# A change to a kernel

A Trainium2 kernel in raw Bass. Each change is traced through the code before it is run; then its result is given, and at the end why.

## The inputs

The reference program's inputs, by name, type and shape:

~~~text
L0_attn_x: float32 [8, 1024, 128]
L0_attn_cos: float32 [256, 128]
L0_attn_sin: float32 [256, 128]
L0_attn_Wq: float32 [128, 1024]
L0_attn_Wk: float32 [128, 3072]
L0_attn_Wv: float32 [128, 3072]
L0_attn_Wb: float32 [128, 24]
L0_attn_Wa: float32 [128, 8]
L0_attn_A_log: float32 [8]
L0_attn_dt_bias: float32 [8]
L0_attn_conv_q: float32 [1024, 4]
L0_attn_conv_k: float32 [3072, 4]
L0_attn_conv_v: float32 [3072, 4]
L0_attn_Wg: float32 [128, 1024]
L0_attn_rms_weight: float32 [128]
L0_attn_Wo: float32 [1024, 128]
L0_ffn_centroids: float32 [8, 128]
L0_ffn_Wp: float32 [128, 128]
L0_ffn_bp: float32 [128]
L0_ffn_W1: float32 [8, 128, 512]
L0_ffn_b1: float32 [8, 512]
L0_ffn_W2: float32 [8, 512, 128]
L0_ffn_b2: float32 [8, 128]
~~~

## The kernel

This version passes the check below. Parts that the changes do not touch are left out, as marked.

~~~python
from contextlib import ExitStack
import concourse.bass as bass
from concourse import mybir
ALU = mybir.AluOpType
ACT = mybir.ActivationFunctionType
AX = mybir.AxisListType
F32 = mybir.dt.float32
F32R = mybir.dt.float32r
P = 128
NB, NT = 8, 1024
NHEAD = 8
NHH = 3
TAPS = 4
HALO = TAPS - 1
CT = 32
R = CT * NHH
LH = 4
NL = NHEAD // LH
NSC = NB * NT // P
CPS = P // CT
NCH = NSC * CPS
TILES = NHEAD * (1 + 2 * NHH)
TPS = TILES // CPS
# ... lines 24 to 30 stand in the diff
def groups(k, act=None):
    return sum(act is None or (g in ON_ACT) == act for s in STAGES[:k] for g in s)
NA, ND = groups(NST, True), groups(NST, False)
EPS_L2 = 1e-6
EPS_RMS = 1e-5
EPS_LN = 1e-5
NE, FF = 8, 512
FC = NE * FF // P
FT = 512
FQ = FT // P
MAX_NORM = 0.95
def need(eng, sem, value):
    if isinstance(value, int) and value <= 0:
        return
    eng.wait_ge(sem, value)
def known(value, low, high):
    return not isinstance(value, int) or low <= value < high
def over(ap, shape, axis):
    return ap.unsqueeze(axis).broadcast_to(shape)
# ... lines 50 to 57 left out
def attn_consts():
# ... lines 59 to 62 left out
    after = (k[:, None] > tok[None, :]).astype(np.float32)
# ... lines 64 to 74 left out
    ident = np.eye(P, dtype=np.float32)
# ... lines 76 to 82 left out
C_ID, C_AFTER, C_UPTO, C_EARLY, C_FIRST = 0, P, 2 * P, 3 * P, 4 * P
# ... lines 84 to 88 left out
def attention_part(nc, x, Wq, Wk, Wv, Wb, Wa, A_log, dt_bias, conv_q, conv_k, conv_v, Wg, rms_weight, Wo,
                   consts, x1):
    ctx = ExitStack()
    with ctx:
        def sb(name, shape, dt=F32):
            return ctx.enter_context(nc.sbuf_tensor(name, shape, dt))
# ... lines 95 to 98 left out
        def sems(name, n=NL):
            return [sem(f"{name}{k}") for k in range(n)]
        xf = x.rearrange("b t d -> (b t) d")
        C = sb("C", [P, C_ALL])
        ident = C[:, C_ID:C_ID + P]
        after = C[R:P, C_AFTER:C_AFTER + R]
# ... lines 105 to 112 left out
        WG = sb("WG", [P, NHEAD * P])
# ... lines 114 to 120 left out
        ones = sb("ones", [P, P])
        BETA = sb("BETA", [P, NCH, NHEAD])
        TAIL = sb("TAIL", [P, NCH, NHEAD])
        HEADD = sb("HEADD", [P, NCH, NHEAD])
        WHOLE = sb("WHOLE", [P, NCH, NHEAD])
        G = TAIL
        pctx = ExitStack()
        with pctx:
# ... lines 129 to 136 left out
            Y = psb("Y", [P, NCH, NHEAD])
# ... lines 138 to 151 left out
            with nc.Block() as block:
                @block.sync
                def _(sp):
# ... lines 155 to 167 left out
                    sp.dma_start(WG[:, :], Wg).then_inc(w_in, 16)
# ... lines 169 to 178 left out
                def _(pool):
                    pool.memset(WALL[:, :, :], 0.0).then_inc(wz, 1)
                    pool.memset(ones[:, :], 1.0).then_inc(wz, 1)
# ... lines 182 to 209 left out
                def _(act):
                    act.wait_ge(w_in, 16 * NW)
                    act.activation(AEXP[:, :], AEXP[:, :], ACT.Exp).then_inc(ta, 1)
                    with act.Fori(0, NLOAD // 2) as t:
                        for b in range(2):
                            n = 2 * t + b
                            act.wait_ge(xlt_ps, n + 1)
                            act.activation(XLT[:, b], PXT[:, b], ACT.Copy).then_inc(xlt_sb, 1)
                            act.wait_ge(raw_sb, n + 1)
                            act.activation(BETA[:, bass.ds(n * 16, 16), :], RAW[:, b, :, 0:NHEAD], ACT.Tanh, scale=0.5).then_inc(bt_sb, 1)
                    act.wait_ge(tv, 1)
                    act.activation(flat(U_), flat(U_), ACT.Exp, scale=-1.0).then_inc(ta, 1)
                    for k in range(12):
                        to = (HEADD, TAIL, WHOLE)[k % 3]
                        m = R if k % 3 == 1 else P
                        act.wait_ge(tab_ps, k + 1)
                        act.activation(flat(to)[0:m, 512 * (k // 3):512 * (k // 3) + 512], PTB[0:m, k % 2], ACT.Exp).then_inc(tab_sb, 1)
                @block.vector
                def _(dve):
                    dve.wait_ge(w_in, 16 * NW)
                    def load(t):
                        for b in range(2):
# ... lines 232 to 236 left out
                            dve.tensor_tensor(Y[:, bass.ds(n * 16, 16), :], RAW[:, b, :, NHEAD:2 * NHEAD],
                                              over(DTB[:, :], [P, 16, NHEAD], 1), ALU.add).then_inc(aw_sb, 1)
# ... lines 239 to 245 left out
                    dve.tensor_scalar(z2, u, 2.0, None, ALU.add).then_inc(tv, 1)
# ... lines 247 to 254 left out
                    for s, c in enumerate((13, 11, 9, 7, 5, 3)):
                        dve.wait_ge(tv, 6 + s)
                        dve.scalar_tensor_tensor(g, g, 1.0 / c, z2, ALU.add, ALU.mult).then_inc(tv, 1)
                    dve.wait_ge(tv, 12)
                    dve.scalar_tensor_tensor(g, g, 1.0, z, ALU.add, ALU.mult).then_inc(prep, 1)
                    dve.tensor_scalar(y, y, 0.0, None, ALU.max).then_inc(prep, 1)
                    dve.wait_ge(prep, 2)
                    dve.scalar_tensor_tensor(g, g, 2.0, y, ALU.mult, ALU.add).then_inc(prep, 1)
                    dve.tensor_scalar(AEXP[:, :], AEXP[:, :], -1.0, None, ALU.mult).then_inc(prep, 1)
                    dve.wait_ge(prep, 4)
                    dve.tensor_tensor(G[:, :, :], G[:, :, :], over(AEXP[:, :], [P, NCH, NHEAD], 1), ALU.mult).then_inc(tv, 1)
                    dve.wait_ge(tv, 13)
                    firsts = G[R:R + 1, 0:NCH:NT // CT, :]
                    dve.tensor_scalar(firsts, firsts, -30000.0, None, ALU.add).then_inc(tv, 2)
                    dve.wait_ge(bt_sb, NLOAD)
                    dve.tensor_scalar(flat(BETA), flat(BETA), 1.0, None, ALU.add).then_inc(prep, 1)
                    dve.tensor_scalar(WO[:, :, :], WO[:, :, :], rms[:, 0:1], None, ALU.mult)
                    dve.wait_ge(prep, 5)
                    dve.wait_ge(tab_sb, 12)
                    dve.tensor_scalar(flat(HEADD), flat(HEADD), sign, None, ALU.mult)
                    dve.tensor_tensor(flat(TAIL)[0:R], flat(TAIL)[0:R], flat(BETA)[0:R], ALU.mult).then_inc(prep, 1)
                    dve.wait_ge(prep, 6)
        XR = sb("XR", [P, 2, P])
        XRES = sb("XRES", [P, 2, P])
        XT = sb("XT", [P, 2, HALO + P])
# ... lines 280 to 286 stand in the diff
        R2 = sb("R2", [P, NL, LH])
        S1 = sb("S1", [P, NL, LH])
# ... lines 289 to 295 stand in the diff
        VP = sb("VP", [P, NL, 2, LH, P])
        UM = [sb(f"UM{m}", [R, NL, LH, R], F32R) for m in range(3)]
        Y1, YA, YB, XB, VB = (sb(name, [R, NL, LH, R], F32R) for name in ("Y1", "YA", "YB", "XB", "VB"))
        IDR = sb("IDR", [R, R], F32R)
        YF = sb("YF", [R, NL, LH, R])
        BZ = sb("BZ", [P, NL, LH, P])
        S = sb("S", [P, NHEAD, P])
        GSIL = sb("GSIL", [P, 2, NHEAD, P])
        SSO = sb("SSO", [P, NHEAD])
        FA = sb("FA", [P, NHEAD])
        FB = sb("FB", [P, NHEAD])
        OG = sb("OG", [P, NHEAD, P])
        OGT = sb("OGT", [P, NHEAD, P])
        YL = sb("YL", [P, P])
        ST = sb("ST", [P, 6])
        MV = sb("MV", [P, 2])
        RS = sb("RS", [P, 1])
        X1 = sb("X1", [P, 2, P])
        spare = sb("spare", [P, 1])
        PP = pb("PP", [P, 2, 512])
        PI = pb("PI", [P, NL, 2, 512])
# ... lines 317 to 324 stand in the diff
        READY = 3 + NL * 2 * (1 + LH)
# ... lines 326 to 335 stand in the diff
             "ogt_ps", "ogt_sb"))
        sso_sb, fa_sb, fb_sb, og_sb, wo_ps, y_sb, st_sb, mv_sb, rs_sb, x1_sb = (sem(n) for n in (
            "sso_sb", "fa_sb", "fb_sb", "og_sb", "wo_ps", "y_sb", "st_sb", "mv_sb", "rs_sb", "x1_sb"))
        def all_steps(eng, program):
            for i in range(4):
                for c in range(CPS):
                    program(i, i % 2, c)
            with eng.Fori(2, NSC // 2) as t:
                for half in range(2):
                    for c in range(CPS):
                        program(2 * t + half, half, c)
            for i in range(NSC, NSC + 2):
                for c in range(CPS):
                    program(i, i % 2, c)
        def bufs(k):
            m = level(k)
            return (Y1, YB, YA)[m], (YA, YB, YA)[m], (YB, YA, YB)[m]
        def target(k, group):
            _, t, w = bufs(k)
            return {"XY": XB, "W": w, "Wt": VB, "V": VB, "T": t, "Y": w, "X": XB, "R": VB, "N": YF}[group]
        def tiles(k):
            before = sum(SLOT_TILES[:k])
            return range(before, before + SLOT_TILES[k])
        def lagged(i, half, m):
# ... lines 360 to 362 left out
        with nc.Block() as block:
            @block.sync
            def _(sp):
                def rows(i):
# ... lines 367 to 369 left out
                def program(i, half, c):
                    if c == 0 and known(i + 1, 1, NSC):
                        need(sp, xt_ps, i)
                        sp.dma_start(XR[:, 1 - half], rows((i + 1) % NSC)).then_inc(xr_in[1 - half], 16)
                    if c == 0 and known(i - 2, 0, NSC):
                        need(sp, y_sb, i - 2)
                        sp.dma_start(XRES[:, half], rows(i - 2)).then_inc(xres_in[half], 16)
                    if c == 3 and known(i - 2, 0, NSC):
                        sp.wait_ge(x1_sb, i - 1)
                        sp.dma_start(out_rows(i - 2), X1[:, half]).then_inc(x1_out[half], 16)
                sp.dma_start(XR[:, 0], rows(0)).then_inc(xr_in[0], 16)
                all_steps(sp, program)
                for b in range(2):
                    sp.wait_ge(x1_out[b], 16 * (NSC // 2))
            @block.tensor
            def _(pe):
                def transpose_x(i, half):
                    pe.wait_ge(xr_in[half], 16 * ((i + 2 - half) // 2) if isinstance(i, int) else 8 * (i + 2 - half))
                    pe.transpose(PG[:, 0, 0:P], XR[:, half], ident).then_inc(xt_ps, 1)
                def project(i, half, m):
                    kind, hh, h = tile_of(m)
                    T = TILES * i + m
                    if m == 0:
                        pe.wait_ge(xt_sb, 2 * i + 2)
                    need(pe, taps_sb, 3 * (T - 1))
                    w = {"q": WQ[:, h], "k": WK[:, hh * NHEAD + h], "v": WV[:, hh * NHEAD + h]}[kind]
                    pe.matmul(ptile(m), w, XT[:, half], start=True, stop=True).then_inc(proj_ps, 1)
                def invert(w, par, k, l):
                    need(pe, inva_sb[l], NA * w + groups(k, True))
                    need(pe, invd_sb[l], ND * w + groups(k, False))
                    if k == 0:
                        pe.wait_ge(y1_sb[l], w + 1)
                    if "W" in STAGES[k]:
                        pe.wait_ge((um0_sb, um1_sb, um2_sb)[level(k)][l], w + 1)
                    y, t, wb = bufs(k)
                    for g, group in enumerate(STAGES[k]):
                        for h in range(LH):
                            to = inv(l, g)[:, h]
                            if group == "XY":
                                mm = pe.transpose(to, f32(y, l)[:, h], ident[0:R, 0:R])
                            elif group == "W":
                                mm = pe.matmul(to, UM[level(k)][:, l, h], XB[:, l, h], start=True, stop=True)
                            elif group == "Wt":
                                mm = pe.matmul(to, XB[:, l, h], UM[level(k)][:, l, h], start=True, stop=True)
                            elif group == "V":
                                mm = pe.matmul(to, VB[:, l, h], wb[:, l, h], start=True, stop=True)
                            elif group == "T":
                                mm = pe.matmul(to, wb[:, l, h], y[:, l, h], start=True, stop=True)
                            elif group == "Y":
                                mm = pe.matmul(to, VB[:, l, h], t[:, l, h], start=True, stop=True)
                            elif group == "X":
                                mm = pe.matmul(to, t[:, l, h], VB[:, l, h], start=True, stop=True)
                            elif group == "R":
# ... lines 423 to 430 stand in the diff
                    prep, invn, run = n - 4, n - 5, n - 6
                    sc = (1 - half)
                    rc, rs = (c - 2) % 4, (half if c < 2 else 1 - half)
                    do_prep, do_inv, do_run = (known(w, 0, NCH) for w in (prep, invn, run))
                    do_post = known(i - 2, 0, NSC)
                    here, ahead = known(i, 0, NSC), known(i + 1, 1, NSC)
                    for k in range(NST):
                        for l in range(NL):
                            if do_inv:
                                invert(invn, (c + 1) % 2, k, l)
                            if do_run and k == 0:
                                need(pe, vp_sb[l], run + 2 if not isinstance(run, int) else min(run + 2, NCH))
                                if c == 0:
                                    pe.wait_ge(ex_sb[l], i if not isinstance(i, int) else min(i, NSC))
                                if c == 2 and do_post:
                                    pe.wait_ge((y_sb, ogt_sb[1])[l], i - 1)
                                need(pe, s_sb[l], run)
                                for h in range(LH):
# ... lines 449 to 455 stand in the diff
                                mm.then_inc(z_ps[l], 1)
                            if do_run and k == 2:
                                pe.wait_ge(z_sb[l], run + 1)
                                for h in range(LH):
                                    mm = pe.matmul(pgh(l)[CT * rc:CT * rc + CT, h], U[:, l, c % 2, h, R:P], BZ[:, l, h],
                                                   start=True, stop=True)
                                mm.then_inc(o_ps[l], 1)
                            if do_prep and k == 3:
                                if do_run:
                                    pe.wait_ge(oc_sb[l], run + 1)
                                else:
# ... lines 467 to 513 stand in the diff
                            if c == 3 and k == 10 and here:
                                pe.wait_ge(gm_sb[l], i + 1)
                                if do_prep:
                                    pe.wait_ge(vp_sb[l], prep + 1)
                                else:
                                    pe.wait_ge(gsil_sb[l], i + 1)
                                    if l == 0:
                                        pe.wait_ge(xt_sb, 2 * i + 3)
                                pe.matmul(PG[0:R, l], after, GM[l], start=True, stop=True).then_inc(d_ps[l], 1)
                            if c == 1 and k == 10 and do_post:
                                pe.wait_ge(og_sb, i - 1)
                                if do_prep:
                                    pe.wait_ge(vp_sb[l], prep + 1)
                                else:
                                    pe.wait_ge(s_sb[l], run + 1)
                                for h in range(LH):
                                    mm = pe.transpose(pgh(l)[:, h], OG[:, l * LH + h], ident)
                                mm.then_inc(ogt_ps[l], 1)
                            if c == 1 and k == 11 and l == 1 and do_post:
                                for m in range(NL):
                                    pe.wait_ge(ogt_sb[m], i - 1)
                                for h in range(NHEAD):
                                    mm = pe.matmul(PG[:, 0, 0:P], OGT[:, h], WO[:, h], start=(h == 0), stop=(h == NHEAD - 1))
# ... lines 537 to 543 left out
            def _(act):
                def silu(j, jh, m):
                    T = TILES * j + m
                    kind, hh, h = tile_of(m)
                    act.wait_ge(taps_sb, 3 * (T + 1))
                    if kind != "v":
                        for l in range(NL):
                            need(act, ks_ps[l], CPS * (j - 1))
                    if kind == "v":
                        to = VT[:, jh, h, :, CT * hh:CT * hh + CT]
                    elif kind == "k":
                        to = KQ[:, jh, h, :, CT * hh:CT * hh + CT]
                    else:
                        to = KQ[:, jh, h, :, R:P]
                    act.activation(to, CY[:, m % 4].rearrange("p (c t) -> p c t", c=CPS), ACT.Silu).then_inc(kqv_sb, 1)
                def tap0(i, half, m):
                    T = TILES * i + m
                    kind, hh, h = tile_of(m)
                    cw = {"q": CWQ[:, h], "k": CWK[:, hh * NHEAD + h], "v": CWV[:, hh * NHEAD + h]}[kind]
                    act.wait_ge(proj_ps, T + 1)
                    need(act, kqv_sb, T - 3)
                    act.activation(CY[:, m % 4], ptile(m)[:, 0:P], ACT.Copy, scale=cw[:, 0:1]).then_inc(tap0_sb, 1)
                def inv_out(w, k, l):
# ... lines 567 to 574 stand in the diff
                    prep, invn, run = n - 4, n - 5, n - 6
                    rc = (c - 2) % 4
                    do_prep, do_inv, do_run = (known(w, 0, NCH) for w in (prep, invn, run))
                    do_post = known(i - 2, 0, NSC)
                    for k in range(NST):
                        for l in range(NL):
                            if do_inv:
                                inv_out(invn, k, l)
                            if l < len(tiles(k)):
                                j, jh, m = lagged(i, half, TPS * c + tiles(k)[l] - 2)
                                if tile_known(j):
                                    silu(j, jh, m)
                            if do_run and k == 1:
                                act.wait_ge(z_ps[l], run + 1)
                                act.activation(BZ[0:R, l], pgh(l, R), ACT.Copy).then_inc(z_sb[l], 1)
                            if do_run and k == 2:
                                act.wait_ge(o_ps[l], run + 1)
                                if c == 2 and do_post:
                                    act.wait_ge(ogt_ps[l], i - 1)
                                rows = slice(CT * rc, CT * rc + CT)
                                act.activation(OG[rows, l * LH:(l + 1) * LH], pgh(l)[rows], ACT.Copy).then_inc(oc_sb[l], 1)
                            if c == 1 and k == 3 and do_post:
                                act.wait_ge(oc_sb[l], run + 1)
                                if l == 0:
                                    need(act, fa_sb, 2 * (i - 2))
                                    need(act, wo_ps, i - 2)
# ... lines 601 to 609 stand in the diff
                                need(act, b_sb[l], prep - 1)
                                for h in range(LH):
                                    op = act.activation(VP[0:R, l, c % 2, h], pgh(l, R)[:, h], ACT.Copy, scale=RT[0:R, l, h:h + 1])
                                op.then_inc(vp_sb[l], 1)
                            if c == 3 and k == 10 and known(i, 0, NSC):
                                act.wait_ge(d_ps[l], i + 1)
                                if do_prep:
                                    for m in range(NL):
                                        act.wait_ge(e2_sb[m], prep + 1)
                                act.activation(EX[:, 2 * l:2 * l + 2].rearrange("p c h t -> p (c h t)"), PG[0:R, l], ACT.Exp).then_inc(ex_sb[l], 1)
                            if c == 1 and k == 10 and do_post:
                                act.wait_ge(ogt_ps[l], i - 1)
                                need(act, wo_ps, i - 2)
                                act.activation(OGT[:, l * LH:(l + 1) * LH], pgh(l), ACT.Copy).then_inc(ogt_sb[l], 1)
                            if l < len(tiles(k)) and tile_known(i):
                                tap0(i, half, TPS * c + tiles(k)[l])
                all_steps(act, program)
            @block.vector
            def _(dve):
                def tap(j, m, s):
                    T = TILES * j + m
                    kind, hh, h = tile_of(m)
                    cw = {"q": CWQ[:, h], "k": CWK[:, hh * NHEAD + h], "v": CWV[:, hh * NHEAD + h]}[kind]
                    dve.wait_ge(tap0_sb, T + 1)
                    need(dve, taps_sb, 3 * T + s - 1)
                    dve.scalar_tensor_tensor(CY[:, m % 4], ptile(m)[:, s:s + P], cw[:, s:s + 1], CY[:, m % 4],
                                             ALU.mult, ALU.add).then_inc(taps_sb, 1)
                def inv_out(w, k, l):
                    for g, group in enumerate(STAGES[k]):
                        if group in ON_ACT:
                            continue
                        dve.wait_ge(inv_ps[l], NG * w + groups(k) + g + 1)
                        to = target(k, group)[:, l]
                        eye = over(ident[0:R, 0:R], [R, LH, R], 1)
                        if group == "V":
# ... lines 645 to 650 stand in the diff
                            op = dve.tensor_copy(to, inv(l, g))
                        op.then_inc(invd_sb[l], 1)
                def program(i, half, c):
                    n = 4 * i + c
                    prep, invn, run = n - 4, n - 5, n - 6
                    do_prep, do_inv, do_run = (known(w, 0, NCH) for w in (prep, invn, run))
                    q = i - 2
                    do_post = known(q, 0, NSC)
                    for k in range(NST):
                        lag = [lagged(i, half, TPS * c + m - 1) for m in tiles(k)]
                        lag = [(j, m) for j, _, m in lag if tile_known(j)]
                        for l in range(NL):
                            if do_inv:
# ... lines 664 to 671 stand in the diff
                                need(dve, s_ps[l], run)
                                for h in range(LH):
                                    op = dve.scalar_tensor_tensor(BZ[:, l, h], pgh(l)[:, h], HEADD[:, run, l * LH + h:l * LH + h + 1],
# ... lines 675 to 720 stand in the diff
                                dve.tensor_tensor(YL[:, :], PG[:, 0, 0:P], XRES[:, half], ALU.add).then_inc(y_sb, 1)
                            if do_post and c == 2 and l == 0 and k == 1:
                                dve.wait_ge(y_sb, q + 1)
                                dve.bn_stats(ST[:, :], YL[:, :]).then_inc(st_sb, 1)
                                dve.wait_ge(st_sb, q + 1)
                                dve.memset(spare[:, :], 0.0)
                                dve.bn_aggr(MV[:, :], ST[:, :]).then_inc(mv_sb, 1)
                                dve.wait_ge(mv_sb, 2 * q + 1)
                                dve.tensor_scalar(MV[:, 1:2], MV[:, 1:2], EPS_LN, None, ALU.add).then_inc(mv_sb, 1)
                            if do_post and c == 2 and l == 0 and k == 10:
                                dve.wait_ge(rs_sb, q + 1)
                                need(dve, x1_out[half], 8 * (q - half) if not isinstance(q, int) else 16 * (q // 2))
# ... lines 733 to 741 stand in the diff
                    dve.tensor_scalar(XT[:, half, 0:HALO], XT[:, 1 - half, P:], C[:, bass.ds(C_KEEP + i % NSC, 1)],
                                      None, ALU.mult).then_inc(xt_sb, 1)
                dve.memset(XT[:, :, :], 0.0).then_inc(ready, 1)
                dve.memset(S[:, :, :], 0.0).then_inc(ready, 1)
                for l in range(NL):
                    for b in range(2):
                        dve.memset(VP[R:P, l, b], 0.0).then_inc(ready, 1)
                        for h in range(LH):
                            dve.tensor_copy(U[R:P, l, b, h, R:P], ident[R:P, R:P]).then_inc(ready, 1)
                dve.tensor_copy(IDR[:, :], ident[0:R, 0:R]).then_inc(ready, 1)
                dve.wait_ge(ready, READY)
                x_in(0, 0)
                all_steps(dve, program)
            @block.gpsimd
            def _(pool):
                def blocks(w, m, l, par):
                    need(pool, inv_ps[l], NG * (w - 1) + groups(3 * m + 2))
                    return pool.tensor_tensor(UM[m][:, l], U[0:R, l, par, :, 0:R], over(merge[m], [R, LH, R], 1), ALU.mult)
# ... lines 760 to 774 stand in the diff
                        for l in range(NL):
                            blocks(prep - 1, 2, l, (c + 1) % 2).then_inc(um2_sb[l], 1)
                    if do_prep:
                        for l in range(NL):
                            heads = slice(l * LH, (l + 1) * LH)
                            pool.wait_ge(r2_sb[l], prep + 1)
                            pool.tensor_tensor(S1[0:R, l], R2[0:R, l], BETA[0:R, prep, heads], ALU.mult).then_inc(s1_sb[l], 1)
                            need(pool, kd_sb[l], prep)
                            pool.tensor_tensor(KDS[0:R, l], R2[0:R, l], TAIL[0:R, prep, heads], ALU.mult).then_inc(kds_sb[l], 1)
                            pool.wait_ge(ex_sb[c // 2], i)
                            pool.wait_ge(s1_sb[l], prep + 1)
# ... lines 786 to 792 stand in the diff
                                                        over(earlier[:, CT * s:CT * s + CT], [R, LH, CT], 1), ALU.mult)
                            op.then_inc(em_sb[l], 1)
                        for l in range(NL):
                            pool.wait_ge(sse_sb[l], 2 * prep + 1)
                            need(pool, vp_sb[l], prep)
                            pool.tensor_tensor(RT[:, l], SSE[:, l], half4[:, 0:LH], ALU.pow).then_inc(rt_sb[l], 1)
                    if c == 3 and known(i, 0, NSC):
                        for l in range(NL):
                            need(pool, ex_sb[l], i)
                            if do_prep:
                                pool.wait_ge(rt_sb[1], prep + 1)
                                pool.wait_ge(em_sb[1], prep + 1)
                            for b in range(2):
                                op = pool.tensor_tensor(GM[l][:, NHEAD * b:NHEAD * b + NHEAD], over(G[R:P, 4 * i + 2 * l + b], [CT, NHEAD, CT], 2),
                                                        over(upto[:, 0:CT], [CT, NHEAD, CT], 1), ALU.mult)
                            op.then_inc(gm_sb[l], 1)
                            pool.wait_ge(gm_sb[l], i + 1)
                    if c == 1 and do_post:
                        pool.wait_ge(fa_sb, 2 * (i - 1))
                        need(pool, og_sb, i - 2)
                        pool.tensor_tensor(FB[:, :], FA[:, :], mhalf[:, :], ALU.pow).then_inc(fb_sb, 1)
                    if c == 2 and do_post:
                        pool.wait_ge(mv_sb, 2 * (i - 1))
                        need(pool, x1_sb, i - 2)
                        pool.tensor_tensor(RS[:, :], MV[:, 1:2], mhalf[:, 0:1], ALU.pow).then_inc(rs_sb, 1)
                    if do_prep:
                        for l in range(NL):
                            pool.wait_ge(u_sb[l], prep + 1)
                            pool.tensor_tensor(EM[0:R, l, :, 0:R], U[0:R, l, c % 2, :, 0:R], over(first, [R, LH, R], 1), ALU.mult).then_inc(seed_sb[l], 1)
                            pool.wait_ge(seed_sb[l], prep + 1)
                            need(pool, invd_sb[l], ND * (prep - 1) + groups(3, False))
                            pool.tensor_tensor(Y1[:, l], EM[0:R, l, :, 0:R], over(ident[0:R, 0:R], [R, LH, R], 1), ALU.add).then_inc(y1_sb[l], 1)
                            blocks(prep, 0, l, c % 2).then_inc(um0_sb[l], 1)
                all_steps(pool, program)
def ffn_part(nc, x1, cent, Wp, bp, W1, b1, W2, b2, consts, out):
    ctx = ExitStack()
    with ctx:
        def sb(name, shape):
            return ctx.enter_context(nc.sbuf_tensor(name, shape, F32))
# ... lines 832 to 837 left out
        C = sb("Cf", [P, C_ALL])
        ident = C[:, C_ID:C_ID + P]
# ... lines 840 to 889 left out
        with nc.Block() as block:
# ... lines 891 to 921 left out
            def _(pe):
# ... lines 923 to 925 left out
                pe.transpose(PC[:, 0:NE], CEN[:, :], ident[0:NE, 0:NE]).then_inc(cen_ps, 1)
# ... lines 927 to 942 left out
                def step(t, b):
# ... lines 944 to 948 left out
                    pe.wait_ge(xt_sb, u + 1)
# ... lines 950 to 977 left out
            def _(act):
                act.wait_ge(w_in, 16 * NWF)
                act.activation(CSQ[:, :], CEN[:, :], ACT.Square, accum_out=cs[:, 0:1]).then_inc(cen, 1)
# ... lines 981 to 985 left out
                def step(t, b):
# ... lines 987 to 990 left out
                    act.activation(XH2[:, :], PR[:, :], ACT.Square, bias=BP[:, 0:1]).then_inc(xh2_sb, 1)
# ... lines 992 to 1017 left out
            def _(dve):
# ... lines 1019 to 1033 left out
                dve.tensor_scalar(CNS[:, 1], CNS[:, 0], -1.0, 1.0, ALU.mult, ALU.add).then_inc(rt, ROUTE - 2)
# ... lines 1035 to 1041 left out
                def step(t, b):
                    u = 2 * t + b
                    dve.wait_ge(xt_ps, u + 1)
                    dve.tensor_copy(XIT[:, b], PT[:, :]).then_inc(xt_sb, 1)
# ... lines 1046 to 1049 left out
                    dve.tensor_tensor(ACC[:, b].rearrange("p q d -> p (q d)"), PC[:, :], XI[:, b].rearrange("p q d -> p (q d)"),
                                      ALU.add).then_inc(acc_sb, 1)
# ... lines 1052 to 1063 left out
                    dve.tensor_scalar(VE[:, :], MV[:, :, 1], EPS_LN, None, ALU.add).then_inc(ln, 1)
# ... lines 1065 to 1152 left out
~~~

## The check

Each version is built for the chip and then run in the instruction-level simulator with its race detector on. The run must end, and the outputs must be finite and agree with the reference within bounds. A version can fail by a data race, a semaphore race, a deadlock, NaN or inf, wrong values, a read of memory that it has not written, or a refusal by the build. The simulator fills memory that was never written with NaN and refuses most reads of bytes that still belong to an earlier tile.

## Change 1, to the kernel above

~~~diff
--- before.py
+++ after.py
@@ -24,7 +24,7 @@
 STAGES = [("XY",)] + 3 * [("W", "Wt"), ("V", "T"), ("Y", "X")] + [("R",), ("N",)]
 NST = len(STAGES)
 NG = sum(len(s) for s in STAGES)
-ON_ACT = ("XY", "W", "Wt", "X", "N")
+ON_ACT = ("XY", "W", "Wt", "X")
 SLOT_TILES = [1] * 10 + [2, 2]
 def level(k):
     return min(max(k - 1, 0) // 3, 2)
@@ -280,7 +280,8 @@
         KQ = sb("KQ", [P, 2, NHEAD, CPS, P])
         VT = sb("VT", [P, 2, NHEAD, CPS, R])
         CY = sb("CY", [P, 4, P])
-        SQ = sb("SQ", [P, NL, LH, P])
+        EM = sb("EM", [P, NL, LH, P])
+        SSQ = sb("SSQ", [P, NL, LH])
         SSE = sb("SSE", [P, NL, LH])
         QSE = sb("QSE", [P, 2, NHEAD])
         RT = sb("RT", [P, NL, LH])
@@ -289,7 +290,6 @@
         KDS = sb("KDS", [P, NL, LH])
         EX = sb("EX", [R, CPS, NHEAD, CT])
         E2 = sb("E2", [R, NL, LH, CT])
-        EM = SQ
         U = sb("U", [P, NL, 2, LH, P])
         KD = sb("KD", [P, NL, 2, LH, P])
         GM = [KD[R:P, l, 0].rearrange("p h (a t) -> p (h a) t", t=CT) for l in range(NL)]
@@ -317,8 +317,6 @@
         PG = pb("PG", [P, NL, 512])
         pgh = lambda l, m=P: PG[0:m, l].rearrange("p (h c) -> p h c", h=LH)
         inv = lambda l, g: PI[0:R, l, g, 0:LH * R].rearrange("p (h c) -> p h c", h=LH)
-        PSS = [PG[:, l, 0:LH] for l in range(NL)]
-        PSQ = [PG[:, l, LH:2 * LH] for l in range(NL)]
         f32 = lambda t, l: t[:, l].bitcast(F32)
         ptile = lambda m: PP[:, m % 2, 0:HALO + P]
         ready = sem("ready")
@@ -326,10 +324,10 @@
         xr_in, xres_in, x1_out = sems("xr_in", 2), sems("xres_in", 2), sems("x1_out", 2)
         xt_ps, xt_sb, proj_ps, tap0_sb, taps_sb, kqv_sb = (sem(n) for n in (
             "xt_ps", "xt_sb", "proj_ps", "tap0_sb", "taps_sb", "kqv_sb"))
-        (sq_sb, ss_ps, gm_sb, d_ps, ex_sb, sse_sb, r2_sb, rt_sb, s1_sb, kds_sb, e2_sb, em_sb, seed_sb, y1_sb,
+        (ssq_sb, gm_sb, d_ps, ex_sb, sse_sb, r2_sb, rt_sb, s1_sb, kds_sb, e2_sb, em_sb, seed_sb, y1_sb,
          kk_ps, u_sb, kr_ps, kd_sb, vr_ps, vp_sb, ks_ps, b_sb, z_ps, z_sb, o_ps, oc_sb, s_ps, s_sb,
          inv_ps, inva_sb, invd_sb, gate_ps, um0_sb, um1_sb, um2_sb, gsil_sb, ogt_ps, ogt_sb) = (sems(n) for n in (
-             "sq_sb", "ss_ps", "gm_sb", "d_ps", "ex_sb", "sse_sb", "r2_sb", "rt_sb", "s1_sb", "kds_sb", "e2_sb",
+             "ssq_sb", "gm_sb", "d_ps", "ex_sb", "sse_sb", "r2_sb", "rt_sb", "s1_sb", "kds_sb", "e2_sb",
              "em_sb", "seed_sb", "y1_sb", "kk_ps", "u_sb", "kr_ps", "kd_sb", "vr_ps", "vp_sb", "ks_ps", "b_sb",
              "z_ps", "z_sb", "o_ps", "oc_sb", "s_ps", "s_sb", "inv_ps", "inva_sb", "invd_sb", "gate_ps",
              "um0_sb", "um1_sb", "um2_sb", "gsil_sb",
@@ -423,8 +421,7 @@
                                 pe.matmul(to, IDR[:, :], XB[:, l, h], start=True, stop=False)
                                 mm = pe.matmul(to, U[0:R, l, par, h, 0:R], f32(XB, l)[:, h], start=False, stop=True)
                             else:
-                                pe.matmul(to, IDR[:, :], YB[:, l, h], start=True, stop=False)
-                                mm = pe.matmul(to, VB[:, l, h], YB[:, l, h], start=False, stop=True)
+                                mm = pe.matmul(to, VB[:, l, h], YB[:, l, h], start=True, stop=True)
                         mm.then_inc(inv_ps[l], 1)
                 def program(i, half, c):
                     n = 4 * i + c
@@ -449,7 +446,7 @@
                                     mm = pe.matmul(pgh(l)[:, h], KQ[:, rs, l * LH + h, rc], S[:, l * LH + h], start=True, stop=True)
                                 mm.then_inc(ks_ps[l], 1)
                             if do_run and k == 1:
-                                pe.wait_ge(inva_sb[l], NA * (run + 1))
+                                pe.wait_ge(invd_sb[l], ND * (run + 1))
                                 pe.wait_ge(b_sb[l], run + 1)
                                 for h in range(LH):
                                     mm = pe.matmul(pgh(l, R)[:, h], YF[:, l, h], BZ[0:R, l, h], start=True, stop=True)
@@ -467,47 +464,44 @@
                                     need(pe, vp_sb[l], prep)
                                     if c == 0:
                                         pe.wait_ge(ex_sb[l], i)
-                                pe.wait_ge(sq_sb[l], prep + 1)
-                                for h in range(LH):
-                                    pe.matmul(PSS[l][:, h:h + 1], SQ[:, l, h], ones[:, 0:1], start=True, stop=True)
-                                    mm = pe.matmul(PSQ[l][CT * c:CT * c + CT, h:h + 1], SQ[:, l, h, R:P], ones[:, 0:1], start=True, stop=True)
-                                mm.then_inc(ss_ps[l], 1)
-                            if do_run and k == 4:
+                                pe.wait_ge(kqv_sb, TILES * i)
+                                for h in range(LH):
+                                    mm = pe.transpose(pgh(l)[:, h], KQ[:, sc, l * LH + h, c], ident)
+                                mm.then_inc(kr_ps[l], 1)
+                            if do_run and k == 5:
                                 if do_prep:
-                                    pe.wait_ge(sse_sb[l], 2 * prep + 2)
+                                    pe.wait_ge(kd_sb[l], prep + 1)
                                 else:
                                     pe.wait_ge(oc_sb[l], run + 1)
                                 for h in range(LH):
                                     mm = pe.matmul(pgh(l)[:, h], KD[0:R, l, c % 2, h], BZ[0:R, l, h], start=True, stop=True)
                                 mm.then_inc(s_ps[l], 1)
-                            if c == 3 and k == 5 and here:
+                            if c == 3 and k == 6 and here:
                                 if do_run:
                                     pe.wait_ge(s_sb[l], run + 1)
                                 elif do_prep:
-                                    pe.wait_ge(sse_sb[l], 2 * prep + 2)
+                                    pe.wait_ge(kd_sb[l], prep + 1)
                                 pe.matmul(PG[:, l], XT[:, half, HALO:], WG[:, l * 512:(l + 1) * 512], start=True, stop=True).then_inc(gate_ps[l], 1)
-                            if c == 3 and k == 6 and l == 0 and ahead:
-                                pe.wait_ge(gsil_sb[0], i + 1)
+                            if c == 3 and k == 8 and l == 0 and ahead:
+                                if do_prep:
+                                    pe.wait_ge(u_sb[0], prep + 1)
+                                else:
+                                    pe.wait_ge(gsil_sb[0], i + 1)
                                 transpose_x(i + 1, 1 - half)
                             if do_prep and k == 7:
-                                pe.wait_ge(sse_sb[l], 2 * prep + 2)
+                                pe.wait_ge(kd_sb[l], prep + 1)
                                 if do_run:
                                     pe.wait_ge(s_sb[l], run + 1)
                                 if c == 3 and here:
                                     pe.wait_ge(gsil_sb[l], i + 1)
-                                if c == 3 and l == 0 and ahead:
-                                    pe.wait_ge(xt_sb, 2 * i + 3)
                                 for h in range(LH):
                                     kq = KQ[:, sc, l * LH + h, c]
                                     mm = pe.matmul(pgh(l, R)[:, h], kq[:, 0:R], kq, start=True, stop=True)
                                 mm.then_inc(kk_ps[l], 1)
-                            if do_prep and k == 8:
+                            if do_prep and k == 9:
                                 pe.wait_ge(u_sb[l], prep + 1)
-                                for h in range(LH):
-                                    mm = pe.transpose(pgh(l, R)[:, h], KQ[:, sc, l * LH + h, c, 0:R], ident)
-                                mm.then_inc(kr_ps[l], 1)
-                            if do_prep and k == 9:
-                                pe.wait_ge(kd_sb[l], prep + 1)
+                                if c == 3 and l == 0 and ahead:
+                                    pe.wait_ge(xt_sb, 2 * i + 3)
                                 for h in range(LH):
                                     mm = pe.transpose(pgh(l, R)[:, h], VT[:, sc, l * LH + h, c], ident)
                                 mm.then_inc(vr_ps[l], 1)
@@ -567,8 +561,6 @@
                     for g, group in enumerate(STAGES[k]):
                         if group in ON_ACT:
                             act.wait_ge(inv_ps[l], NG * w + groups(k) + g + 1)
-                            if group == "N":
-                                need(act, z_ps[l], w)
                             act.activation(target(k, group)[:, l], inv(l, g), ACT.Copy).then_inc(inva_sb[l], 1)
                 def program(i, half, c):
                     n = 4 * i + c
@@ -601,9 +593,22 @@
                                 for h in range(l * LH, (l + 1) * LH):
                                     op = act.activation(OGT[:, h], OG[:, h], ACT.Square, accum_out=SSO[:, h:h + 1])
                                 op.then_inc(sso_sb, 1)
-                            if c == 3 and k == 5 and known(i, 0, NSC):
+                            if do_prep and k == 3:
+                                act.wait_ge(kr_ps[l], prep + 1)
+                                need(act, y1_sb[l], prep)
+                                need(act, sse_sb[l], 2 * prep)
+                                for h in range(LH):
+                                    op = act.activation(EM[:, l, h], pgh(l)[:, h], ACT.Square, accum_out=SSQ[:, l, h:h + 1])
+                                op.then_inc(ssq_sb[l], 1)
+                            if c == 3 and k == 6 and known(i, 0, NSC):
                                 act.wait_ge(gate_ps[l], i + 1)
                                 act.activation(GSIL[:, half, l * LH:(l + 1) * LH], pgh(l), ACT.Silu).then_inc(gsil_sb[l], 1)
+                            if do_prep and k == 4:
+                                act.wait_ge(kds_sb[l], prep + 1)
+                                need(act, s_ps[l], prep - 1)
+                                for h in range(LH):
+                                    op = act.activation(KD[0:R, l, c % 2, h], pgh(l, R)[:, h], ACT.Copy, scale=KDS[0:R, l, h:h + 1])
+                                op.then_inc(kd_sb[l], 1)
                             if do_prep and k == 9:
                                 act.wait_ge(vr_ps[l], prep + 1)
                                 act.wait_ge(rt_sb[l], prep + 1)
@@ -645,6 +650,9 @@
                             op = dve.tensor_tensor(to, inv(l, g), eye, ALU.add)
                         elif group == "T":
                             op = dve.tensor_tensor(to, f32(bufs(k)[0], l), inv(l, g), ALU.add)
+                        elif group == "N":
+                            need(dve, z_ps[l], w)
+                            op = dve.tensor_tensor(to, f32(YB, l), inv(l, g), ALU.add)
                         elif group == "R":
                             op = dve.scalar_tensor_tensor(to, inv(l, g), -1.0, eye, ALU.mult, ALU.add)
                         else:
@@ -664,8 +672,10 @@
                                 inv_out(invn, k, l)
                             if lag and l == 0:
                                 tap(*lag[0], 1)
-                            if lag and l == 1:
+                            if len(lag) == 1 and l == 1:
                                 tap(*lag[0], 3)
+                            if len(lag) == 2 and l == 1:
+                                tap(*lag[1], 1)
                             if do_run and k == 0:
                                 dve.wait_ge(ks_ps[l], run + 1)
                                 dve.wait_ge(vp_sb[l], run + 1)
@@ -675,46 +685,41 @@
                                                                   VP[:, l, c % 2, h], ALU.mult, ALU.add)
                                 op.then_inc(b_sb[l], 1)
                             if do_prep and k == 3:
-                                dve.wait_ge(ss_ps[l], prep + 1)
+                                dve.wait_ge(ssq_sb[l], prep + 1)
                                 need(dve, rt_sb[l], prep)
-                                dve.tensor_scalar(SSE[:, l], PSS[l], EPS_L2, None, ALU.add).then_inc(sse_sb[l], 1)
+                                dve.tensor_scalar(SSE[:, l], SSQ[:, l], EPS_L2, None, ALU.add).then_inc(sse_sb[l], 1)
                                 rows = slice(CT * c, CT * c + CT)
-                                dve.tensor_scalar(QSE[rows, 1 - half, l * LH:(l + 1) * LH], PSQ[l][rows], EPS_L2, None, ALU.add).then_inc(sse_sb[l], 1)
+                                dve.tensor_scalar(QSE[rows, 1 - half, l * LH:(l + 1) * LH], SSQ[R:P, l], EPS_L2, None, ALU.add).then_inc(sse_sb[l], 1)
                                 dve.wait_ge(sse_sb[l], 2 * prep + 1)
                                 need(dve, kds_sb[l], prep)
                                 dve.reciprocal(R2[0:R, l], SSE[0:R, l]).then_inc(r2_sb[l], 1)
-                            if do_run and k == 4:
+                            if do_run and k == 5:
                                 dve.wait_ge(s_ps[l], run + 1)
                                 for h in range(LH):
                                     hd = l * LH + h
                                     op = dve.scalar_tensor_tensor(S[:, hd], S[:, hd], WHOLE[:, run, hd:hd + 1], pgh(l)[:, h],
                                                                   ALU.mult, ALU.add)
                                 op.then_inc(s_sb[l], 1)
-                            if c == 3 and k == 6 and l == 0 and known(i + 1, 1, NSC):
+                            if c == 3 and k == 8 and l == 0 and known(i + 1, 1, NSC):
                                 x_in(i + 1, 1 - half)
+                            if do_post and c == 1 and k == 7:
+                                dve.wait_ge(fb_sb, q + 1)
+                                dve.wait_ge(gsil_sb[1], q + 1)
+                                for h in range(l * LH, (l + 1) * LH):
+                                    op = dve.scalar_tensor_tensor(OG[:, h], OG[:, h], FB[:, h:h + 1], GSIL[:, half, h], ALU.mult, ALU.mult)
+                                if l == 1:
+                                    op.then_inc(og_sb, 1)
                             if do_prep and k == 7:
                                 dve.wait_ge(kk_ps[l], prep + 1)
                                 dve.wait_ge(em_sb[l], prep + 1)
                                 need(dve, o_ps[l], prep - 1)
                                 dve.tensor_tensor(U[0:R, l, c % 2], pgh(l, R), EM[0:R, l], ALU.mult).then_inc(u_sb[l], 1)
-                            if do_prep and k == 8:
-                                dve.wait_ge(kr_ps[l], prep + 1)
-                                dve.wait_ge(kds_sb[l], prep + 1)
-                                need(dve, s_ps[l], prep - 1)
-                                dve.tensor_tensor(KD[0:R, l, c % 2], pgh(l, R), over(KDS[0:R, l], [R, LH, P], 2), ALU.mult).then_inc(kd_sb[l], 1)
                             if do_post and c == 1 and k == 5 and l == 0:
                                 dve.wait_ge(sso_sb, 2 * q + 2)
                                 need(dve, fb_sb, q)
                                 dve.tensor_scalar(FA[:, :], QSE[:, half], EPS_RMS * P, None, ALU.mult).then_inc(fa_sb, 1)
                                 dve.wait_ge(fa_sb, 2 * q + 1)
                                 dve.scalar_tensor_tensor(FA[:, :], SSO[:, :], 1.0 / P, FA[:, :], ALU.mult, ALU.add).then_inc(fa_sb, 1)
-                            if do_post and c == 1 and k == 9:
-                                dve.wait_ge(fb_sb, q + 1)
-                                dve.wait_ge(gsil_sb[1], q + 1)
-                                for h in range(l * LH, (l + 1) * LH):
-                                    op = dve.scalar_tensor_tensor(OG[:, h], OG[:, h], FB[:, h:h + 1], GSIL[:, half, h], ALU.mult, ALU.mult)
-                                if l == 1:
-                                    op.then_inc(og_sb, 1)
                             if do_post and c == 1 and k == 11 and l == 1:
                                 dve.wait_ge(wo_ps, q + 1)
                                 dve.wait_ge(xres_in[half], 8 * (q + 2 - half) if not isinstance(q, int) else 16 * ((q + 2) // 2))
@@ -733,9 +738,10 @@
                                 dve.tensor_scalar(X1[:, half], YL[:, :], MV[:, 0:1], RS[:, 0:1], ALU.subtract, ALU.mult).then_inc(x1_sb, 1)
                             if lag and l == 0:
                                 tap(*lag[0], 2)
-                        if len(lag) > 1:
-                            for s in (1, 2, 3):
-                                tap(*lag[1], s)
+                            if len(lag) == 2:
+                                if l == 1:
+                                    tap(*lag[1], 2)
+                                tap(*lag[l], 3)
                 def x_in(i, half):
                     dve.wait_ge(xt_ps, i + 1)
                     dve.tensor_copy(XT[:, half, HALO:], PG[:, 0, 0:P]).then_inc(xt_sb, 1)
@@ -760,15 +766,7 @@
                 def program(i, half, c):
                     n = 4 * i + c
                     prep = n - 4
-                    sc = 1 - half
                     do_prep, do_post = known(prep, 0, NCH), known(i - 2, 0, NSC)
-                    if do_prep:
-                        for l in range(NL):
-                            heads = slice(l * LH, (l + 1) * LH)
-                            pool.wait_ge(kqv_sb, TILES * i)
-                            need(pool, y1_sb[l], prep)
-                            kq = KQ[:, sc, heads, c]
-                            pool.tensor_tensor(SQ[:, l], kq, kq, ALU.mult).then_inc(sq_sb[l], 1)
                     if known(prep - 1, 0, NCH):
                         for l in range(NL):
                             blocks(prep - 1, 1, l, (c + 1) % 2).then_inc(um1_sb[l], 1)
@@ -786,7 +784,7 @@
                             need(pool, em_sb[l], prep)
                             pool.tensor_tensor(E2[:, l], EX[:, c, heads], over(S1[0:R, l], [R, LH, CT], 2), ALU.mult).then_inc(e2_sb[l], 1)
                             pool.wait_ge(e2_sb[l], prep + 1)
-                            pool.wait_ge(ss_ps[l], prep + 1)
+                            pool.wait_ge(ssq_sb[l], prep + 1)
                             need(pool, u_sb[l], prep)
                             for s in range(P // CT):
                                 op = pool.tensor_tensor(EM[0:R, l, :, CT * s:CT * s + CT], E2[:, l],
~~~

### Trace

1. The hunks, in diff order.
 - `ON_ACT` loses "N", so NA and ND shift by one per chunk.
 - `SQ` goes; `EM` is its own buffer, [P, NL, LH, P], and `SSQ` [P, NL, LH] is new.
 - `PSS` and `PSQ` (views of PG) go. Semaphores `sq_sb` and `ss_ps` go; `ssq_sb` is new.
 - PE group "N": one matmul of VB and YB instead of two.
 - PE k==1: waits `invd_sb` instead of `inva_sb`.
 - PE k==3: transposes all of KQ into PG[l] and raises `kr_ps`. The S matmul moves from k==4 to k==5 and waits `kd_sb`. Gate moves to k==6, transpose_x to k==8, and the VT transpose at k==9 waits `u_sb`.
 - ACT: drops the N wait, adds Square into EM/SSQ at k==3, and writes KD at k==4.
 - DVE: takes "N", reads SSQ, updates S at k==5, runs x_in at k==8 and OG scaling at k==7, loses the KD write, and reorders taps.
 - Pool: loses the SQ product and waits `ssq_sb` before EM.

2. Group "N". The old PSUM value was YB + VB.T·YB. Now `pe.matmul(to, VB..., YB..., start=True, stop=True)` gives the product, and DVE adds `f32(YB, l)`. At k=11, level is 2, and YB is the level-2 `w` buffer written by Y and read by the old code as well. The overwrite of YF is guarded by `need(dve, z_ps[l], w)`. DVE's inv_out now handles V, T, Y, R and N; the last increment for chunk w makes `invd_sb` ND*(w+1), which is exactly what PE waits for before z. The sum is correct and ordered.

3. Square at k==3. PE transposes `KQ[:, sc, l * LH + h, c]` after `kqv_sb >= TILES * i`. The result is [token, d], so accumulation along the free dimension gives one sum per token: keys in partitions 0–95, queries in 96–127. ACT writes all of SSQ before raising `ssq_sb`, so both DVE reads find written bytes. Does Square overwrite an EM still in use? It waits `y1_sb >= prep`; y1 of prep-1 follows the seed, which follows `u_sb`, so DVE and Pool are finished with it. SSQ reuse is covered by `sse_sb >= 2*prep`. Both closed.

4. QSE. `QSE[rows, 1 - half, ...]` is written from `SSQ[R:P, l]`: 32 partitions from quadrant 3 to quadrant c. It has only one tensor input, so the rule on two SBUF inputs in different quadrants does not apply. The values are the query sums for chunk c.

5. PG[l] before the k==3 transpose. At n=4 (i=1, c=0) run is -2, so PE takes the else branch: `need(pe, vp_sb[l], 0)` passes and `ex_sb[l] >= 1` orders it after the exp read of the gate decay. At n=5 it needs `vp_sb >= 1`. From n=6 it waits `oc_sb >= run+1`. The bank is free each time.

6. KD, whose producer has moved to another engine and an earlier slot. KD is [P, NL, 2, LH, P]: two slots, chosen by c % 2. With `prep, invn, run = n - 4, n - 5, n - 6`, run is prep - 2, so both fall on the same slot. ACT at k==4:
 `act.wait_ge(kds_sb[l], prep + 1)`
 `need(act, s_ps[l], prep - 1)`
 then it writes KD and does `op.then_inc(kd_sb[l], 1)`.
 PE at k==5:
 `if do_prep: pe.wait_ge(kd_sb[l], prep + 1)`
 then matmuls from `KD[0:R, l, c % 2, h]` and `mm.then_inc(s_ps[l], 1)`.
 Which `s_ps` does ACT need? One increment occurs per run, so the value after run r is r+1. ACT's prep-1 equals run+1: the increment from this very step's run.

7. Counts by hand, l=0.
 - n=4: prep=0, run=-2. ACT needs s_ps >= -1, which `need` skips. KD slot 0 is written; kd_sb=1.
 - n=5: prep=1, run=-1. ACT needs s_ps >= 0, skipped. Slot 1 is written; kd_sb=2.
 - n=6 (i=1, c=2): prep=2, run=0. ACT at k==4 needs s_ps >= 1, and s_ps is 0 because no run has happened. PE at k==5 has do_run and do_prep true and needs kd_sb >= 3, while kd_sb is 2.
 Could anything else raise them? The old DVE increment of `kd_sb` is removed, leaving ACT's as the only one; `s_ps` has only the PE increment at k==5. ACT waits for PE and PE waits for ACT.

8. Could an instruction slip past? ACT issues its queue in program order, so its KD writes stay behind its `s_ps` wait, and PE's S matmul stays behind its `kd_sb` wait. In the old code DVE wrote KD at k==8, after PE had read the slot at k==4, so the same wait on `s_ps` was met. Now the write and its consumer's bank release lie the other way round. The wait on s_ps is also what protects slot 0, which still holds KD of run 0. A middle trip has the same form (prep=102, run=100: ACT wants 101, PE wants 103), but none is reached.

9. Do n=4 to n=6 reach that point? At n=6 before k==4, Square of prep=2 needs `kr_ps >= 3`; PE's transpose needs `oc_sb >= 1`, from ACT k==2, from `o_ps`, all earlier in program order. DVE then writes SSE and R2, Pool raises `kds_sb` to 3 after `need(pool, kd_sb[l], prep)` with prep=2, met by kd_sb=2. So ACT gets past `kds_sb` and stops on `s_ps`.

10. Other moves. transpose_x at k==8 waits `u_sb[0]` with prep, else gsil. Its bank is read by x_in, and the VT transpose for l==0 waits `xt_sb >= 2*i+3`, closing that reuse. Gate at k==6 waits `s_sb`, or `kd_sb` if only prep is live. Taps in a two-tile slot run lag[0] 1,2,3, then lag[1] 1,2,3, matching `need(dve, taps_sb, 3 * T + s - 1)`. OG scaling at k==7 follows fa at k==5 and Pool's fb. None of these produces an earlier fault.

11. The forecast is a hang at n=6: ACT waiting for `s_ps[0] >= 1` and PE waiting for `kd_sb[0] >= 3`, on every schedule. The earlier accesses in steps 2 to 5 are ordered and legal as far as the printed lines show, so nothing ranks ahead of it.

Verdict before the run: it deadlocks (chance of passing: 2 in 100).

### Result

The version deadlocked.

~~~text
DeadlockException: Deadlock detected!
simulate(): machine quiescent with 30 timeline(s) still parked — deadlock:
  core 0 I-10157: parked on SemWait { wait: SyncWait { sync_type: semaphore, id: 178, ant_name: Some("s_ps0"), wait_mode: sem_ge_imm, wait_value: Some(1), wait_reg: None }, receive_overhead_ns: 8 }
  core 0 I-1079: parked on SemWait { wait: SyncWait { sync_type: semaphore, id: 160, ant_name: Some("kd_sb0"), wait_mode: sem_ge_imm, wait_value: Some(3), wait_reg: None }, receive_overhead_ns: 29 }
  core 0 I-15434: parked on SemWait { wait: SyncWait { sync_type: semaphore, id: 125, ant_name: Some("tap0_sb"), wait_mode: sem_ge_imm, wait_value: Some(89), wait_reg: None }, receive_overhead_ns: 11 }
[cut]
~~~

## Trying a fix

Step 7 found it: I-10157 is ACT waiting for `s_ps0` 1, I-1079 PE waiting for `kd_sb0` 3; DVE's `tap0_sb0`-like third wait, `tap0_sb` 89, follows ACT's stop. The repair must read the old KD slot before PG takes the new keys, without extra KD slots.

~~~diff
--- before.py
+++ after.py
@@ -458,7 +458,12 @@
                                                    start=True, stop=True)
                                 mm.then_inc(o_ps[l], 1)
+                            if do_run and k == 3:
+                                pe.wait_ge(oc_sb[l], run + 1)
+                                for h in range(LH):
+                                    mm = pe.matmul(pgh(l)[:, h], KD[0:R, l, c % 2, h], BZ[0:R, l, h], start=True, stop=True)
+                                mm.then_inc(s_ps[l], 1)
                             if do_prep and k == 3:
                                 if do_run:
-                                    pe.wait_ge(oc_sb[l], run + 1)
+                                    pe.wait_ge(s_sb[l], run + 1)
                                 else:
                                     need(pe, vp_sb[l], prep)
@@ -469,17 +474,9 @@
                                     mm = pe.transpose(pgh(l)[:, h], KQ[:, sc, l * LH + h, c], ident)
                                 mm.then_inc(kr_ps[l], 1)
-                            if do_run and k == 5:
+                            if c == 3 and k == 6 and here:
                                 if do_prep:
                                     pe.wait_ge(kd_sb[l], prep + 1)
-                                else:
-                                    pe.wait_ge(oc_sb[l], run + 1)
-                                for h in range(LH):
-                                    mm = pe.matmul(pgh(l)[:, h], KD[0:R, l, c % 2, h], BZ[0:R, l, h], start=True, stop=True)
-                                mm.then_inc(s_ps[l], 1)
-                            if c == 3 and k == 6 and here:
-                                if do_run:
+                                elif do_run:
                                     pe.wait_ge(s_sb[l], run + 1)
-                                elif do_prep:
-                                    pe.wait_ge(kd_sb[l], prep + 1)
                                 pe.matmul(PG[:, l], XT[:, half, HALO:], WG[:, l * 512:(l + 1) * 512], start=True, stop=True).then_inc(gate_ps[l], 1)
                             if c == 3 and k == 8 and l == 0 and ahead:
@@ -685,4 +682,11 @@
                                                                   VP[:, l, c % 2, h], ALU.mult, ALU.add)
                                 op.then_inc(b_sb[l], 1)
+                            if do_run and k == 3:
+                                dve.wait_ge(s_ps[l], run + 1)
+                                for h in range(LH):
+                                    hd = l * LH + h
+                                    op = dve.scalar_tensor_tensor(S[:, hd], S[:, hd], WHOLE[:, run, hd:hd + 1], pgh(l)[:, h],
+                                                                  ALU.mult, ALU.add)
+                                op.then_inc(s_sb[l], 1)
                             if do_prep and k == 3:
                                 dve.wait_ge(ssq_sb[l], prep + 1)
@@ -694,11 +698,4 @@
                                 need(dve, kds_sb[l], prep)
                                 dve.reciprocal(R2[0:R, l], SSE[0:R, l]).then_inc(r2_sb[l], 1)
-                            if do_run and k == 5:
-                                dve.wait_ge(s_ps[l], run + 1)
-                                for h in range(LH):
-                                    hd = l * LH + h
-                                    op = dve.scalar_tensor_tensor(S[:, hd], S[:, hd], WHOLE[:, run, hd:hd + 1], pgh(l)[:, h],
-                                                                  ALU.mult, ALU.add)
-                                op.then_inc(s_sb[l], 1)
                             if c == 3 and k == 8 and l == 0 and known(i + 1, 1, NSC):
                                 x_in(i + 1, 1 - half)
~~~

At k==3 the S matmul waits only for `oc_sb`, DVE empties PG, and then the keys are transposed. ACT's `s_ps` wait at k==4 is therefore met by an earlier PE instruction. DVE updates S before it waits for `ssq_sb`, so no new cycle forms. The gate must now wait for `kd_sb`, since `s_sb` no longer covers ACT's read of PG. No space is added; a race hidden behind n=6 is the main risk. Chance of passing: 82 in 100.

The patched version passed the check.

The run confirms that the cycle is gone in the simulator; the patched version was not run on a chip. The patch cures it. It gives up the S matmul's later slot and holds the transpose until DVE has updated S. Left behind is the now redundant `s_sb` wait at `k == 7`. "`tap0_sb0`-like" names no semaphore: it is `tap0_sb`. "without extra KD slots" is no need of the fault: four slots, picked by the chunk modulo four and with ACT's `s_ps` wait lowered to `prep - 3`, would break the cycle too; their fit is not shown.

## Why change 1 failed

A reuse wait may only ask for an increment that can come before the write that it guards. The rule comes from each engine's program order. Before the change the S matmul at `k == 4` read the slot before DVE wrote it at `k == 8`. Neither wait is spurious.

The code decides the cycle. On a chip it would hang too: the Trainium skill's "Debugging Trainium Hangs" names unsatisfiable semaphore waits as a cause.

The trace in hindsight. The forecast was right, by the right cause. Steps 6 and 7 decided it, and step 9 correctly shows that n=6 is reached. The result confirms that no earlier fault stopped the run. The trace's readings of the N sum, the SSQ writes and the tap order concern code that the patched version leaves as the change wrote it, so its pass supports them in the simulator. The steps that decide the case rest on printed lines.

To carry over. When a buffer's write, or the read that frees the buffer, moves in the program, solve the waits of writer and reader for the same iteration: the writer's reuse wait must not need an increment that its reader gives only after that very write.
